# A change to a kernel

A Trainium2 kernel in Tile. Each change is traced through the code before it is run; then its result is given, and at the end why.

## The reference

~~~python
import numpy as np
import jax
import jax.numpy as jnp
def _softmax(x, axis=-1):
    return jax.nn.softmax(x, axis=axis)
def _gelu(x):
    return jax.nn.gelu(x, approximate=True)
def _silu(x):
    return jax.nn.silu(x)
def _sigmoid(x):
    return jax.nn.sigmoid(x)
def _layernorm(x, axis=-1, eps=1e-05):
    m = jnp.mean(x, axis=axis, keepdims=True)
    v = jnp.var(x, axis=axis, keepdims=True)
    return (x - m) / jnp.sqrt(v + eps)
def _scatter_add(tgt, idx, src, axis=0):
    return tgt.at[idx].add(src)
def _segment_sum(src, seg, n):
    return jax.ops.segment_sum(src, seg, n)
kernel_name = 'mk_sandwich_d1_jaxref_r4_da796e'
def setup_inputs(seed: int=0):
    np.random.seed(seed)
    _w = jnp.asarray
    def _L0_attn_setup():
        import jax, jax.numpy as jnp
        import numpy as np
        N_HEAD = 16
        N_EMBED = 512
        N_BLOCK = 512
        THETA = 10000.0
        def _rope_cos_sin(n_head, head_dim):
            freqs = THETA ** (-(jnp.arange(0, head_dim, 2, dtype=jnp.float32) / head_dim))
            t = jnp.arange(n_head, dtype=jnp.float32)
            ang = jnp.outer(t, freqs)
            return (jnp.cos(ang)[None, :, None, :], jnp.sin(ang)[None, :, None, :])
        def _apply_rope(x, cos, sin):
            B, H, T, hd = x.shape
            xp = x.reshape(B, H, T, hd // 2, 2)
            a, b = (xp[..., 0], xp[..., 1])
            out = jnp.stack([a * cos - b * sin, a * sin + b * cos], axis=-1)
            return out.reshape(B, H, T, hd)
        key = jax.random.key(seed)
        ks = jax.random.split(key, 5)
        E = N_EMBED
        x = jax.random.normal(ks[0], (2, 512, E), dtype=jnp.float32)
        s = 1.0 / np.sqrt(E)
        w_attn = jax.random.normal(ks[1], (E, 3 * E), dtype=jnp.float32) * s
        b_attn = jnp.zeros((3 * E,), dtype=jnp.float32)
        w_proj = jax.random.normal(ks[2], (E, E), dtype=jnp.float32) * s
        b_proj = jnp.zeros((E,), dtype=jnp.float32)
        return {'x': x, 'w_attn': w_attn, 'b_attn': b_attn, 'w_proj': w_proj, 'b_proj': b_proj}
    _L0_attn_in = _L0_attn_setup()
    def _L0_ffn_setup():
        import jax, jax.numpy as jnp
        import numpy as np
        EPS = 1e-06
        Q_B = 128.0
        def layer_norm(x):
            mean = jnp.mean(x, axis=-1, keepdims=True)
            var = jnp.var(x, axis=-1, keepdims=True)
            return (x - mean) / jnp.sqrt(var + EPS)
        def absmax_quant(x):
            gamma = jnp.max(jnp.abs(x), axis=-1, keepdims=True)
            x_hat = jnp.clip(x * Q_B / gamma, -Q_B + EPS, Q_B - EPS)
            return x_hat * gamma / Q_B
        def ternarize_weights(w):
            gamma = jnp.mean(jnp.abs(w))
            return jnp.sign(jnp.round(w / (gamma + EPS))) * gamma
        def bitlinear(x, w):
            xn = layer_norm(x)
            x_hat = xn + jax.lax.stop_gradient(absmax_quant(xn) - xn)
            w_hat = w + jax.lax.stop_gradient(ternarize_weights(w) - w)
            return jnp.einsum('bsd,od->bso', x_hat, w_hat)
        key = jax.random.key(seed)
        k1, k2, k3 = jax.random.split(key, 3)
        B, S, D = (4, 512, 512)
        x = jax.random.normal(k1, (B, S, D), dtype=jnp.float32)
        w_fc = jax.random.normal(k2, (4 * D, D), dtype=jnp.float32) / np.sqrt(D)
        w_proj = jax.random.normal(k3, (D, 4 * D), dtype=jnp.float32) / np.sqrt(4 * D)
        return {'x': x, 'w_fc': w_fc, 'w_proj': w_proj}
    _L0_ffn_in = _L0_ffn_setup()
    _d = {'L0_attn_x': _L0_attn_in['x'], 'L0_attn_w_attn': _L0_attn_in['w_attn'], 'L0_attn_b_attn': _L0_attn_in['b_attn'], 'L0_attn_w_proj': _L0_attn_in['w_proj'], 'L0_attn_b_proj': _L0_attn_in['b_proj'], 'L0_ffn_w_fc': _L0_ffn_in['w_fc'], 'L0_ffn_w_proj': _L0_ffn_in['w_proj']}
    _x0 = _d['L0_attn_x']
    _d['L0_attn_x'] = jax.random.normal(jax.random.fold_in(jax.random.key(seed), 1), (8, 512, 512), dtype=_x0.dtype)
    del _x0
    return _d
def reference(L0_attn_x, L0_attn_w_attn, L0_attn_b_attn, L0_attn_w_proj, L0_attn_b_proj, L0_ffn_w_fc, L0_ffn_w_proj):
    def _L0_attn_ref(x, w_attn, b_attn, w_proj, b_proj):
        import jax, jax.numpy as jnp
        import numpy as np
        N_HEAD = 16
        N_EMBED = 512
        N_BLOCK = 512
        THETA = 10000.0
        def _rope_cos_sin(n_head, head_dim):
            freqs = THETA ** (-(jnp.arange(0, head_dim, 2, dtype=jnp.float32) / head_dim))
            t = jnp.arange(n_head, dtype=jnp.float32)
            ang = jnp.outer(t, freqs)
            return (jnp.cos(ang)[None, :, None, :], jnp.sin(ang)[None, :, None, :])
        def _apply_rope(x, cos, sin):
            B, H, T, hd = x.shape
            xp = x.reshape(B, H, T, hd // 2, 2)
            a, b = (xp[..., 0], xp[..., 1])
            out = jnp.stack([a * cos - b * sin, a * sin + b * cos], axis=-1)
            return out.reshape(B, H, T, hd)
        B, T, E = x.shape
        H = N_HEAD
        hd = E // H
        qkv = x @ w_attn + b_attn
        q, k, v = jnp.split(qkv, 3, axis=-1)
        q = q.reshape(B, T, H, hd).transpose(0, 2, 1, 3)
        k = k.reshape(B, T, H, hd).transpose(0, 2, 1, 3)
        v = v.reshape(B, T, H, hd).transpose(0, 2, 1, 3)
        cos, sin = _rope_cos_sin(H, hd)
        q = _apply_rope(q, cos, sin)
        k = _apply_rope(k, cos, sin)
        scores = jnp.einsum('bhtd,bhsd->bhts', q, k)
        causal = jnp.tril(jnp.ones((T, T), dtype=bool))
        scores = jnp.where(causal[None, None], scores, jnp.float32(-jnp.inf))
        attn = jax.nn.softmax(scores, axis=-1) * E ** (-0.5)
        o = jnp.einsum('bhts,bhsd->bhtd', attn, v)
        o = o.transpose(0, 2, 1, 3).reshape(B, T, E)
        return o @ w_proj + b_proj
    def _L0_ffn_ref(x, w_fc, w_proj):
        import jax, jax.numpy as jnp
        import numpy as np
        EPS = 1e-06
        Q_B = 128.0
        def layer_norm(x):
            mean = jnp.mean(x, axis=-1, keepdims=True)
            var = jnp.var(x, axis=-1, keepdims=True)
            return (x - mean) / jnp.sqrt(var + EPS)
        def absmax_quant(x):
            gamma = jnp.max(jnp.abs(x), axis=-1, keepdims=True)
            x_hat = jnp.clip(x * Q_B / gamma, -Q_B + EPS, Q_B - EPS)
            return x_hat * gamma / Q_B
        def ternarize_weights(w):
            gamma = jnp.mean(jnp.abs(w))
            return jnp.sign(jnp.round(w / (gamma + EPS))) * gamma
        def bitlinear(x, w):
            xn = layer_norm(x)
            x_hat = xn + jax.lax.stop_gradient(absmax_quant(xn) - xn)
            w_hat = w + jax.lax.stop_gradient(ternarize_weights(w) - w)
            return jnp.einsum('bsd,od->bso', x_hat, w_hat)
        h = bitlinear(x, w_fc)
        h = jax.nn.gelu(h, approximate=False)
        return bitlinear(h, w_proj)
    x = L0_attn_x
    x = x + _layernorm(_L0_attn_ref(_layernorm(x, axis=-1), L0_attn_w_attn, L0_attn_b_attn, L0_attn_w_proj, L0_attn_b_proj), axis=-1)
    x = x + _layernorm(_L0_ffn_ref(_layernorm(x, axis=-1), L0_ffn_w_fc, L0_ffn_w_proj), axis=-1)
    return x
_drawn_inputs = setup_inputs
def setup_inputs(seed=0):
    import zlib
    import numpy as np
    out = dict(_drawn_inputs(seed))
    spreads = {'L0_attn_b_attn': (0.0, 0.1), 'L0_attn_b_proj': (0.0, 0.1)}
    factors = {}
    for name, (base, spread) in spreads.items():
        noise = np.random.default_rng([zlib.crc32(name.encode()), seed]).standard_normal(out[name].shape)
        drawn = base * np.exp(spread * noise) if base else spread * noise
        out[name] = jnp.asarray(drawn.astype(out[name].dtype))
    for name, factor in factors.items():
        out[name] = (out[name] * factor).astype(out[name].dtype)
    return out
~~~

## The kernel

This version passes the check below.

~~~python
from contextlib import ExitStack
import concourse.bass as bass
import concourse.tile as tile
from concourse import mybir
from concourse.bass import ts
from concourse.masks import make_causal_mask, make_identity
from concourse._compat import with_exitstack
F32 = mybir.dt.float32
F32R = mybir.dt.float32r
F16 = mybir.dt.float16
BF16 = mybir.dt.bfloat16
I32 = mybir.dt.int32
AF = mybir.ActivationFunctionType
ALU = mybir.AluOpType
AX = mybir.AxisListType
PSUM = bass.MemoryType.PSUM
DRAM = bass.MemoryType.DRAM
P = 128
N_HEAD = 16
HD = 32
THETA = 10000.0
EPS_LN = 1e-5
EPS_BIT = 1e-6
Q_B = 128.0
Q_S = 32768.0
MASKED = -float(2.0**100)
EXP_SHIFT = 5.5
KR = 3 * HD
KM = KR + 8
@with_exitstack
def block_kernel(
    ctx: ExitStack,
    tc: tile.TileContext,
    x: bass.AP,
    w_attn: bass.AP,
    b_attn: bass.AP,
    w_proj: bass.AP,
    b_proj: bass.AP,
    w_fcT: bass.AP,
    w_outT: bass.AP,
    rope: bass.AP,
    out: bass.AP,
):
    nc = tc.nc
    B, T, E = x.shape
    FF = w_fcT.shape[1]
    NT = T // P
    NE = E // P
    NF = FF // P
    NG = N_HEAD // 4
    const = ctx.enter_context(tc.tile_pool(name="const", bufs=1))
    dram = ctx.enter_context(tc.tile_pool(name="dram", bufs=1, space=DRAM))
    wp_ = ctx.enter_context(tc.tile_pool(name="wp_", bufs=3))
    xin = ctx.enter_context(tc.tile_pool(name="xin", bufs=2))
    x1p = ctx.enter_context(tc.tile_pool(name="x1p", bufs=5))
    act1 = ctx.enter_context(tc.tile_pool(name="act1", bufs=1))
    srcp = ctx.enter_context(tc.tile_pool(name="srcp", bufs=1))
    hp_ = ctx.enter_context(tc.tile_pool(name="hp", bufs=1))
    pp = ctx.enter_context(tc.tile_pool(name="pp", bufs=2))
    rowp = ctx.enter_context(tc.tile_pool(name="rowp", bufs=3))
    tp = ctx.enter_context(tc.tile_pool(name="tp", bufs=2))
    small = ctx.enter_context(tc.tile_pool(name="small", bufs=4))
    ps_sc = ctx.enter_context(tc.tile_pool(name="ps_sc", bufs=2, space=PSUM))
    ps_mm = ctx.enter_context(tc.tile_pool(name="ps_mm", bufs=3, space=PSUM))
    ps_o = ctx.enter_context(tc.tile_pool(name="ps_o", bufs=1, space=PSUM))
    def row_tile():
        return rowp.tile([P, 512], F32, tag="row", name="row")
    def mm_tile():
        return ps_mm.tile([P, 512], F32, tag="mm", name="mm")
    def sc_tile():
        return ps_sc.tile([P, 2, 512], F32, tag="sc", name="sc")
    def tiny(n=1, name="tiny"):
        return small.tile([P, n], F32, tag=f"{name}{n}", name=name)
    def f(ap):
        return ap.bitcast(F32)
    ident = const.tile([P, P], F32)
    make_identity(nc, ident)
    ident_b = const.tile([P, P], BF16)
    make_identity(nc, ident_b)
    mask_b = const.tile([P, P], BF16)
    make_causal_mask(nc, mask_b, mask_val=MASKED)
    ones = const.tile([P, P], F32)
    nc.gpsimd.memset(ones, 1.0)
    mhalf = const.tile([P, 1], F32)
    nc.gpsimd.memset(mhalf, -0.5)
    shift = const.tile([P, 1], F32)
    nc.gpsimd.memset(shift, EXP_SHIFT)
    def inv_sqrt(dst, var, eps):
        nc.gpsimd.tensor_scalar(dst, var, eps, None, ALU.add)
        nc.gpsimd.tensor_tensor(dst, dst, mhalf, ALU.pow)
    def stats(*rows):
        st = small.tile([P, 4, 6], F32, tag="st", name="st")
        mv = tiny(2, "mv")
        for j, r in enumerate(rows):
            nc.vector.bn_stats(st[:, j, :], r)
        nc.vector.bn_aggr(mv, st[:, : len(rows), :])
        return mv
    def split(dst_hi, dst_lo, src):
        nc.scalar.copy(dst_hi, src)
        nc.vector.tensor_tensor(dst_lo, src, f(dst_hi), ALU.subtract)
    def transpose4(rows):
        tr = mm_tile()
        for k in range(NE):
            nc.tensor.transpose(tr[:, ts(k, P)], rows[:, ts(k, P)], ident)
        return tr
    brow = hp_.tile([1, 2 * E], F32, tag="h", name="brow")
    nc.sync.dma_start(out=brow, in_=b_attn[None, : 2 * E])
    cs = const.tile([P, 2, E // 2], F32)
    nc.sync.dma_start(
        out=cs.rearrange("p a f -> p (a f)"),
        in_=rope.rearrange("a f -> (a f)").partition_broadcast(P),
    )
    def rotate(dst, w, c, s, eng):
        np_, n = w.shape[0], w.shape[1]
        wv = w.rearrange("p s (f two) -> p s f two", two=2)
        dv = dst.rearrange("p s (f two) -> p s f two", two=2)
        a, bb = wv[:, :, :, 0], wv[:, :, :, 1]
        m = w.shape[2] // 2
        c = c[:np_, None, :].to_broadcast([np_, n, m])
        s = s[:np_, None, :].to_broadcast([np_, n, m])
        t1, t2 = (
            rowp.tile([P, n, m], F32, tag="row", name=f"rope{k}") for k in range(2)
        )
        eng.tensor_tensor(t1[:np_], a, c, ALU.mult)
        eng.tensor_tensor(t2[:np_], bb, s, ALU.mult)
        eng.tensor_tensor(dv[:, :, :, 0], t1[:np_], t2[:np_], ALU.subtract)
        t3, t4 = (
            rowp.tile([P, n, m], F32, tag="row", name=f"rope{k}") for k in range(2)
        )
        eng.tensor_tensor(t3[:np_], a, s, ALU.mult)
        eng.tensor_tensor(t4[:np_], bb, c, ALU.mult)
        eng.tensor_tensor(dv[:, :, :, 1], t3[:np_], t4[:np_], ALU.add)
    brot = srcp.tile([1, 2, E], F32, tag="src", name="brot")
    rotate(
        brot, brow.rearrange("p (s f) -> p s f", s=2), cs[:, 0, :], cs[:, 1, :], nc.gpsimd
    )
    bqk_ps = mm_tile()
    for s in range(2):
        for g in range(NG):
            n = s * NG + g
            nc.tensor.matmul(
                bqk_ps[:, n : n + 1], brot[0:1, s, ts(g, P)], ones[0:1, 0:1], start=True, stop=True
            )
    bqk = const.tile([P, 2 * NG], F32)
    nc.vector.tensor_copy(bqk, bqk_ps[:, : 2 * NG])
    w_dram = {}
    def w_tile():
        return wp_.tile([P, 1024], F32R, tag="w", name="wt")
    def keep(key, wt):
        w_dram[key] = dram.tile([P, 1024], F32, tag=f"wd{key}", name="wd")
        nc.sync.dma_start(out=w_dram[key], in_=f(wt))
    def weights(key):
        wt = w_tile()
        nc.sync.dma_start(out=f(wt), in_=w_dram[key])
        return wt
    wr = w_attn.rearrange("(c p) f -> p c f", p=P)
    def qk_weights(b, s, g):
        key = f"{'qk'[s]}{g}"
        if b:
            wt = weights(key)
        else:
            w = x1p.tile([P, NE, P], F32, tag="x1", name="wraw")
            nc.sync.dma_start(out=w, in_=wr[:, :, s * E + g * P : s * E + (g + 1) * P])
            rot = x1p.tile([P, NE, P], F32, tag="x1", name="rot")
            at = slice(g * P // 2, (g + 1) * P // 2)
            rotate(rot, w, cs[:, 0, at], cs[:, 1, at], nc.gpsimd if s else nc.vector)
            rot = rot.rearrange("p c f -> p (c f)")
            wt = w_tile()
            nc.scalar.copy(wt[:, 0:512], rot)
            nc.vector.tensor_tensor(wt[:, 512:1024], rot, f(wt[:, 0:512]), ALU.subtract)
            keep(key, wt)
        return wt.rearrange("p (h k f) -> p h k f", h=2, k=NE)
    vs = const.tile([P, E], F32)
    bvs = const.tile([P, E], F32)
    vinv = const.tile([P, NE], F32)
    def v_scales():
        bv = row_tile()
        nc.sync.dma_start(out=bv, in_=b_attn[2 * E : 3 * E].partition_broadcast(P))
        wabs = hp_.tile([P, NE, E], F32, tag="h", name="wabs")
        nc.sync.dma_start(out=wabs, in_=wr[:, :, 2 * E : 3 * E])
        nc.scalar.activation(wabs, wabs, AF.Abs)
        tot = mm_tile()
        for k in range(NE):
            nc.tensor.matmul(tot, ones, wabs[:, k, :], start=(k == 0), stop=(k == NE - 1))
        ab = row_tile()
        nc.scalar.activation(ab, bv, AF.Abs)
        bnd = row_tile()
        nc.vector.scalar_tensor_tensor(
            bnd, tot, float(E) ** 0.5 * 1.001, ab, ALU.mult, ALU.add
        )
        nc.vector.tensor_scalar(bnd, bnd, 2.0**-40, 2.0**80, ALU.max, ALU.min)
        ex = row_tile()
        nc.vector.tensor_scalar(
            ex.bitcast(I32), bnd.bitcast(I32), 0x7F800000, None, ALU.bitwise_and
        )
        nc.vector.reciprocal(vs, ex)
        nc.vector.tensor_scalar(vs, vs, 2.0**14, None, ALU.mult)
        nc.vector.tensor_tensor(bvs, bv, vs, ALU.mult)
        inv = row_tile()
        nc.vector.tensor_scalar(inv, ex, 2.0**-14, None, ALU.mult)
        vi = mm_tile()
        for k in range(NE):
            nc.tensor.matmul(
                vi[:, k : k + 1], inv[0:1, ts(k, P)], ones[0:1, 0:1], start=True, stop=True
            )
        nc.vector.tensor_copy(vinv, vi[:, :NE])
    def v_weights(b, half):
        keys = [f"v{half}{h}" for h in range(2)]
        if b:
            wts = [weights(key) for key in keys]
        else:
            if half == 0:
                v_scales()
            w = hp_.tile([P, NE, 256], F32, tag="h", name="wraw")
            at = slice(half * 256, (half + 1) * 256)
            nc.sync.dma_start(out=w, in_=wr[:, :, 2 * E + half * 256 : 2 * E + (half + 1) * 256])
            nc.vector.tensor_tensor(
                w, w, vs[:, None, at].to_broadcast([P, NE, 256]), ALU.mult
            )
            w = w.rearrange("p c f -> p (c f)")
            wts = [w_tile() for _ in range(2)]
            nc.scalar.copy(wts[0], w)
            nc.vector.tensor_tensor(wts[1], w, f(wts[0]), ALU.subtract)
            for key, wt in zip(keys, wts):
                keep(key, wt)
        return [wt.rearrange("p (k f) -> p k f", k=NE) for wt in wts]
    bp_bc = const.tile([P, E], F32)
    nc.sync.dma_start(out=bp_bc, in_=b_proj.partition_broadcast(P))
    wph = const.tile([P, NE, E], F32R)
    wpl = const.tile([P, NE, E], F32R)
    def proj_weights():
        raw = hp_.tile([P, NE, E], F32, tag="h", name="wpraw")
        nc.sync.dma_start(out=raw, in_=w_proj.rearrange("(c p) f -> p c f", p=P))
        for k in range(NE):
            nc.vector.tensor_scalar(raw[:, k, :], raw[:, k, :], vinv[:, k : k + 1], None, ALU.mult)
        nc.scalar.copy(wph, raw)
        nc.vector.tensor_tensor(wpl, raw, f(wph), ALU.subtract)
    wfc = const.tile([P, NE, FF], BF16)
    wout = const.tile([P, NF, E], BF16)
    def ternarize(src, dst, n):
        dst = dst.rearrange("p c f -> p (c f)")
        total = dst.shape[1]
        piece = 2048
        nump = total // piece
        per = piece // src.shape[2] if src.shape[2] < piece else 1
        def load(i):
            t = hp_.tile([P, piece], F32, tag="h", name="tw")
            nc.sync.dma_start(
                out=t.rearrange("p (c f) -> p c f", c=per), in_=src[:, i * per : (i + 1) * per, :]
            )
            return t
        sums = const.tile([P, nump], F32, tag=f"tsum{n}", name="tsum")
        for i in range(nump):
            t = load(i)
            nc.scalar.activation(t, t, AF.Abs, accum_out=sums[:, i : i + 1])
        psum = const.tile([P, 1], F32, tag=f"tps{n}", name="tps")
        nc.vector.tensor_reduce(psum, sums, AX.X, ALU.add)
        tot = mm_tile()
        nc.tensor.matmul(tot[:, 0:1], ones, psum, start=True, stop=True)
        inv_n = 1.0 / (P * total)
        half = const.tile([P, 1], F32, tag=f"thalf{n}", name="thalf")
        nhalf = const.tile([P, 1], F32, tag=f"tnhalf{n}", name="tnhalf")
        gq = const.tile([P, 1], F32, tag=f"tgq{n}", name="tgq")
        nc.vector.tensor_scalar(half, tot[:, 0:1], inv_n, EPS_BIT, ALU.mult, ALU.add)
        nc.vector.tensor_scalar(half, half, 0.5, None, ALU.mult)
        nc.vector.tensor_scalar(nhalf, half, -1.0, None, ALU.mult)
        nc.vector.tensor_scalar(gq, tot[:, 0:1], inv_n, 1.0 / Q_S, ALU.mult, ALU.mult)
        for i in range(nump):
            t = load(i)
            for j in range(2):
                neg = hp_.tile([P, piece // 2], BF16, tag="junk", name="neg")
                tj = t[:, ts(j, piece // 2)]
                nc.vector.tensor_scalar(neg, tj, nhalf, None, ALU.is_lt)
                nc.vector.scalar_tensor_tensor(
                    dst[:, ts(2 * i + j, piece // 2)], tj, half, neg, ALU.is_gt, ALU.subtract
                )
        return gq
    NST = 3
    stacks = [const.tile([KM, 2, 2, T], F32R, tag=f"st{n}", name="st") for n in range(NST)]
    for st in stacks:
        for j in range(2):
            nc.gpsimd.memset(f(st[KR:KM, j, 1, :]), 1.0)
    nmxs = [const.tile([P, NT * 17], F32R, tag=f"nmx{n}", name="nmx") for n in range(2)]
    for t in nmxs:
        nc.gpsimd.memset(f(t), 0.0)
    NV = 5
    vts = [const.tile([P, N_HEAD, 2 * HD + 1], F16, tag=f"vt{n}", name="vt") for n in range(NV)]
    for t in vts:
        nc.gpsimd.memset(t[:, :, 2 * HD : 2 * HD + 1], 1.0)
    def prepare_x(b):
        xT = [act1.tile([P, NE, T], F32R, tag=f"xT{h}", name="xT") for h in range(2)]
        for c in range(NT):
            xc = xin.tile([P, E], F32, tag="x", name="xc")
            nc.sync.dma_start(out=xc, in_=x[b, ts(c, P), :])
            mv = stats(xc)
            r, nm = tiny(name="r"), tiny(name="nm")
            inv_sqrt(r, mv[:, 1:2], EPS_LN)
            nc.gpsimd.tensor_scalar(nm, mv[:, 0:1], -1.0, None, ALU.mult)
            xn = row_tile()
            nc.gpsimd.tensor_scalar(xn, xc, nm, r, ALU.add, ALU.mult)
            tr = transpose4(xn).rearrange("p (k t) -> p k t", t=P)
            split(xT[0][:, :, ts(c, P)], xT[1][:, :, ts(c, P)], tr)
            yield
        return xT
    PASSES = ((0, 0), (1, 0), (0, 1))
    def values(b, xT, vt):
        for half in range(2):
            w = v_weights(b, half)
            for c in range(NT):
                ps = mm_tile()
                n = 0
                for hw, hx in PASSES:
                    for k in range(NE):
                        nc.tensor.matmul(
                            ps[:, :256],
                            xT[hx][:, k, ts(c, P)],
                            w[hw][:, k, :],
                            start=(n == 0),
                            stop=(n == 3 * NE - 1),
                        )
                        n += 1
                v = rowp.tile([P, 8, HD], F32, tag="v", name="v", bufs=2)
                nc.vector.tensor_tensor(
                    v,
                    ps[:, :256].rearrange("p (h d) -> p h d", d=HD),
                    bvs[:, ts(half, 256)].rearrange("p (h d) -> p h d", d=HD),
                    ALU.add,
                )
                hi = vt[c][:, ts(half, 8), 0:HD]
                nc.vector.tensor_copy(hi, v)
                nc.gpsimd.tensor_tensor(vt[c][:, ts(half, 8), HD : 2 * HD], v, hi, ALU.subtract)
                yield
    def queries_keys(b, g, xT, sts):
        src = srcp.tile([P, 4, T], F32R, tag="src", name="src")
        for s in range(2):
            w = qk_weights(b, s, g)
            ps = mm_tile()
            n = 0
            for hw, hx in PASSES:
                for k in range(NE):
                    nc.tensor.matmul(
                        ps, w[:, hw, k, :], xT[hx][:, k, :], start=(n == 0), stop=(n == 3 * NE - 1)
                    )
                    n += 1
            bias = bqk[:, s * NG + g : s * NG + g + 1]
            hi, lo = (src[:, 1, :], src[:, 0, :]) if s == 0 else (src[:, 2, :], src[:, 3, :])
            nc.scalar.activation(hi, ps, AF.Identity, bias=bias)
            nc.vector.scalar_tensor_tensor(lo, ps, bias, f(hi), ALU.add, ALU.subtract)
            yield
        for j in range(4):
            st = sts[j // 2]
            rows = slice(j * HD, (j + 1) * HD)
            for n, sl in enumerate((slice(1, 3), slice(1, 4, 2), slice(0, 3, 2))):
                nc.sync.dma_start(out=f(st[ts(n, HD), j % 2, :, :]), in_=f(src[rows, sl, :]))
    def maxima(st, nmx):
        nm = small.tile([P, NT, 2], F32, tag="nmax", name="nmax")
        for i in range(NT):
            n = (i + 1) * P
            sc = sc_tile()
            for j in range(2):
                nc.tensor.matmul(
                    sc[:, j, : max(n, 256)],
                    st[0:KR, j, 0, ts(i, P)],
                    st[0:KR, j, 1, : max(n, 256)],
                    start=True,
                    stop=False,
                )
                nc.tensor.matmul(sc[:, j, ts(i, P)], ident_b, mask_b, start=False, stop=True)
            nc.vector.tensor_reduce(nm[:, i, :], sc[:, :, :n], AX.X, ALU.max, negate=True)
            yield
        v = nmx.rearrange("p (i s) -> p i s", s=17)
        hi, lo = v[:, :, 0:9:8], v[:, :, 4:13:8]
        nc.vector.tensor_copy(hi, nm)
        nc.vector.tensor_tensor(lo, nm, f(hi), ALU.subtract)
        tr = mm_tile()
        for i in range(NT):
            nc.tensor.transpose(tr[:16, ts(i, P)], f(nmx[:, ts(i, 16)]), ident)
        mt = srcp.tile([16, T], F32R, tag="mt", name="mt", bufs=2)
        nc.scalar.copy(mt, tr[:16, :])
        for j in range(2):
            nc.sync.dma_start(out=f(st[KR:KM, j, 0, :]), in_=f(mt[8 * j : 8 * j + 8, :]))
        yield
    def probabilities(st):
        halves = []
        b_ps = None
        def exps(ps, shape):
            p = pp.tile([P, *shape], F32, tag="p", name="p")
            hi = pp.tile([P, *shape], F16, tag="ph", name="ph", bufs=4)
            lo = pp.tile([P, *shape], F16, tag="pl", name="pl", bufs=4)
            nc.scalar.activation(p, ps, AF.Exp, bias=shift)
            nc.vector.tensor_copy(hi, p)
            nc.gpsimd.tensor_tensor(lo, p, hi, ALU.subtract)
            return hi, lo
        def key_block(dst, j, c, q0):
            nc.tensor.matmul(
                dst, st[:, j, 1, ts(c, P)], st[:, j, 0, q0 * P :], start=True, stop=False
            )
        for j in range(2):
            ps = sc_tile()
            for c in range(2):
                key_block(ps[:, c, : T - c * P], j, c, c)
                nc.tensor.matmul(ps[:, c, :P], mask_b, ident_b, start=False, stop=True)
            flat = ps.rearrange("p c q -> p (c q)")
            halves.append(exps(flat[:, : 7 * P], [7 * P]))
            yield
        ps = sc_tile()
        for j in range(2):
            key_block(ps[:, j, : 2 * P], j, 3, 2)
            nc.tensor.matmul(ps[:, j, P : 2 * P], mask_b, ident_b, start=False, stop=True)
            key_block(ps[:, j, 2 * P :], j, 2, 2)
            nc.tensor.matmul(ps[:, j, 2 * P : 3 * P], mask_b, ident_b, start=False, stop=True)
        halves.append(exps(ps[:, :, P:], [2, 3 * P]))
        yield
        return halves
    def weighted(h0, halves, vt, on):
        for j in range(2):
            h = h0 + j
            o = ps_o.tile([P, NT, 2 * HD + 1], F32, tag="o", name="o")
            for i in range(NT):
                blocks = []
                for c in range(i + 1):
                    for half in range(2):
                        if c < 2:
                            t = halves[j][half]
                            at = i * P if c == 0 else (3 + i) * P
                        else:
                            t = halves[2][half][:, j, :]
                            at = 0 if c == 3 else (i - 1) * P
                        blocks.append((t[:, at : at + P], vt[c][:, h, :]))
                for n, (pt, v) in enumerate(blocks):
                    nc.tensor.matmul(
                        o[:, i, :], pt, v, start=(n == 0), stop=(n == len(blocks) - 1)
                    )
            rs = tiny(NT, "rs")
            nc.vector.reciprocal(rs, o[:, :, 2 * HD])
            os_ = small.tile([P, NT, HD], F32, tag="os", name="os", bufs=2)
            nc.vector.tensor_reduce(
                os_,
                o[:, :, : 2 * HD].rearrange("p i (a d) -> p i d a", a=2),
                AX.X,
                ALU.add,
            )
            nc.vector.scalar_tensor_tensor(
                on[:, :, ts(h, HD)],
                os_,
                float(E) ** -0.5,
                rs[:, :, None].to_broadcast([P, NT, HD]),
                ALU.mult,
                ALU.mult,
            )
            yield
    def norm_coeffs(mv, scale=None):
        nm, r = tiny(name="nm"), tiny(name="r")
        nc.gpsimd.tensor_scalar(nm, mv[:, 0:1], -1.0, None, ALU.mult)
        if scale is None:
            inv_sqrt(r, mv[:, 1:2], EPS_LN)
        else:
            nc.gpsimd.tensor_scalar(r, mv[:, 1:2], scale, scale, ALU.mult, ALU.mult)
            inv_sqrt(r, r, EPS_LN)
            nc.gpsimd.tensor_scalar(r, r, scale, None, ALU.mult)
        return nm, r
    def project(b, i, on):
        tr = transpose4(on[:, i, :]).rearrange("p (k t) -> p k t", t=P)
        oT = [tp.tile([P, NE, P], F32R, tag=f"oT{h}", name="oT", bufs=1) for h in range(2)]
        split(oT[0], oT[1], tr)
        yield
        ps = mm_tile()
        n = 0
        for w, o in ((wph, oT[0]), (wpl, oT[0]), (wph, oT[1])):
            for k in range(NE):
                nc.tensor.matmul(ps, o[:, k, :], w[:, k, :], start=(n == 0), stop=(n == 3 * NE - 1))
                n += 1
        y = row_tile()
        nc.vector.tensor_tensor(y, ps, bp_bc, ALU.add)
        nm, r = norm_coeffs(stats(y))
        nc.gpsimd.tensor_scalar(y, y, nm, r, ALU.add, ALU.mult)
        x1 = x1p.tile([P, E], F32, tag="x1", name="x1")
        nc.sync.dma_start(out=x1, in_=x[b, ts(i, P), :])
        nc.gpsimd.tensor_tensor(x1, x1, y, ALU.add)
        yield
        return x1
    def quantised_T(rows, top):
        s = tiny(name="qs")
        nc.vector.reciprocal(s, top)
        nc.gpsimd.tensor_scalar(s, s, Q_S, None, ALU.mult)
        nc.vector.tensor_scalar(rows, rows, s, Q_S, ALU.mult, ALU.min)
        for o in range(rows.shape[1] // 512):
            tr = transpose4(rows[:, ts(o, 512)]).rearrange("p (k t) -> p k t", t=P)
            hT = [tp.tile([P, NE, P], F16, tag=f"hT{h}", name="hT") for h in range(2)]
            nc.scalar.copy(hT[0], tr)
            nc.vector.scalar_tensor_tensor(hT[1], tr, -Q_S, hT[0], ALU.max, ALU.subtract)
            yield hT
    def feed_forward(b, c, x1):
        mv = stats(x1)
        nm = tiny(name="nm")
        nc.gpsimd.tensor_scalar(nm, mv[:, 0:1], -1.0, None, ALU.mult)
        xs = row_tile()
        nc.gpsimd.tensor_scalar(xs, x1, nm, 1.0, ALU.add, ALU.mult)
        top = tiny(name="top")
        nc.vector.tensor_reduce(top, xs, AX.X, ALU.max, apply_absolute_value=True)
        r1, v2, sc = tiny(name="r1"), tiny(name="v2"), tiny(name="fsc")
        inv_sqrt(r1, mv[:, 1:2], EPS_LN)
        nc.gpsimd.tensor_scalar(v2, mv[:, 1:2], r1, r1, ALU.mult, ALU.mult)
        inv_sqrt(v2, v2, EPS_BIT)
        nc.gpsimd.tensor_scalar(sc, top, r1, v2, ALU.mult, ALU.mult)
        nc.gpsimd.tensor_scalar(sc, sc, gq_fc, None, ALU.mult)
        (xsT,) = list(quantised_T(xs, top))
        yield
        h = hp_.tile([P, FF], F32, tag="h", name="h")
        hsum = tiny(2, "hsum")
        for o2 in range(2):
            ps = sc_tile()
            for o1 in range(2):
                o = 2 * o2 + o1
                for n in range(2 * NE):
                    nc.tensor.matmul(
                        ps[:, o1, :],
                        xsT[n % 2][:, n // 2, :],
                        wfc[:, n // 2, ts(o, 512)],
                        start=(n == 0),
                        stop=(n == 2 * NE - 1),
                    )
            nc.scalar.activation(
                h[:, ts(o2, 1024)],
                ps.rearrange("p a f -> p (a f)"),
                AF.Gelu,
                scale=sc,
                accum_out=hsum[:, o2 : o2 + 1],
            )
            yield
        nm = tiny(name="hnm")
        nc.vector.tensor_scalar(nm, hsum[:, 0:1], hsum[:, 1:2], -1.0 / FF, ALU.add, ALU.mult)
        hsq = tiny(2, "hsq")
        for o2 in range(2):
            nc.gpsimd.tensor_scalar(h[:, ts(o2, 1024)], h[:, ts(o2, 1024)], nm, 1.0, ALU.add, ALU.mult)
        for o2 in range(2):
            junk = hp_.tile([P, 1024], BF16, tag="junk", name="junk")
            nc.scalar.activation(
                junk, h[:, ts(o2, 1024)], AF.Square, accum_out=hsq[:, o2 : o2 + 1]
            )
        top = tiny(name="htop")
        nc.vector.tensor_reduce(top, h, AX.X, ALU.max, apply_absolute_value=True)
        r, sc = tiny(name="hr"), tiny(name="hsc")
        nc.gpsimd.tensor_scalar(r, hsq[:, 0:1], hsq[:, 1:2], 1.0 / FF, ALU.add, ALU.mult)
        inv_sqrt(r, r, EPS_BIT)
        nc.gpsimd.tensor_scalar(sc, top, r, gq_out, ALU.mult, ALU.mult)
        yield
        ps = ps_o.tile([P, E], F32, tag="o", name="y")
        for o, hT in enumerate(quantised_T(h, top)):
            for n in range(2 * NE):
                k = n // 2
                nc.tensor.matmul(
                    ps,
                    hT[n % 2][:, k, :],
                    wout[:, o * NE + k, :],
                    start=(o == 0 and n == 0),
                    stop=(o == 3 and n == 2 * NE - 1),
                )
            yield
        nm, r = norm_coeffs(stats(ps), sc)
        y = row_tile()
        nc.vector.tensor_scalar(y, ps, nm, r, ALU.add, ALU.mult)
        nc.gpsimd.tensor_tensor(y, y, x1, ALU.add)
        nc.sync.dma_start(out=out[b, ts(c, P), :], in_=y)
        yield
    def drain(gen):
        r = None
        while True:
            try:
                next(gen)
            except StopIteration as s:
                return s.value
    pair_no = [0]
    for b in range(B):
        xT = drain(prepare_x(b))
        vt = [vts[(b * NT + c) % NV] for c in range(NT)]
        drain(values(b, xT, vt))
        if b == 0:
            proj_weights()
            gq_fc = ternarize(w_fcT.rearrange("(c p) f -> p c f", p=P), wfc, 0)
            gq_out = ternarize(w_outT.rearrange("(c p) f -> p c f", p=P), wout, 1)
        on = act1.tile([P, NT, E], F32, tag="on", name="on")
        for g in range(NG):
            sts = [stacks[(pair_no[0] + n) % NST] for n in range(2)]
            drain(queries_keys(b, g, xT, sts))
            for p in range(2):
                n = pair_no[0]
                pair_no[0] += 1
                drain(maxima(sts[p], nmxs[n % 2]))
                halves = drain(probabilities(sts[p]))
                drain(weighted(4 * g + 2 * p, halves, vt, on))
        x1s = [drain(project(b, i, on)) for i in range(NT)]
        for c in range(NT):
            drain(feed_forward(b, c, x1s[c]))
def kernel(
    L0_attn_x,
    L0_attn_w_attn,
    L0_attn_b_attn,
    L0_attn_w_proj,
    L0_attn_b_proj,
    L0_ffn_w_fc,
    L0_ffn_w_proj,
):
    import concourse.bacc as bacc
    import numpy as np
    from concourse.bass_utils import run_bass_kernel_spmd
    freqs = np.float32(THETA) ** -(np.arange(0, HD, 2, dtype=np.float32) / np.float32(HD))
    angles = np.outer(np.arange(N_HEAD, dtype=np.float32), freqs).reshape(-1)
    rope = np.stack([np.cos(angles), np.sin(angles)]).astype(np.float32)
    given = {
        "x": np.asarray(L0_attn_x),
        "w_attn": np.asarray(L0_attn_w_attn),
        "b_attn": np.asarray(L0_attn_b_attn),
        "w_proj": np.asarray(L0_attn_w_proj),
        "b_proj": np.asarray(L0_attn_b_proj),
        "w_fcT": np.asarray(L0_ffn_w_fc).T,
        "w_outT": np.asarray(L0_ffn_w_proj).T,
        "rope": rope,
    }
    nc = bacc.Bacc("TRN2", target_bir_lowering=False, num_devices=1)
    arrays, args = {}, []
    for name, a in given.items():
        a = np.ascontiguousarray(a)
        arrays[f"in_{name}"] = a
        args.append(
            nc.dram_tensor(
                f"in_{name}", a.shape, mybir.dt.from_np(a.dtype), kind="ExternalInput"
            ).ap()
        )
    args.append(nc.dram_tensor("out", given["x"].shape, F32, kind="ExternalOutput").ap())
    with tile.TileContext(nc) as tc:
        block_kernel(tc, *args)
    r = run_bass_kernel_spmd(nc, [arrays], core_ids=[0])
    return r.results[0]["out"]
~~~

## The check

Each version is built for the chip and then run in the instruction-level simulator with its race detector on. The run must end, and the outputs must be finite and agree with the reference within bounds. A version can fail by a data race, a semaphore race, a deadlock, NaN or inf, wrong values, a read of memory that it has not written, or a refusal by the build. The simulator fills memory that was never written with NaN and refuses most reads of bytes that still belong to an earlier tile. Tile gives a tile its slot at its first write; tiles of one tag take their slots in the order in which the code first writes them, while other ready work may be reordered; a deadlock over slots is found when the kernel is built.

## Change 1, to the kernel above

~~~diff
--- before.py
+++ after.py
@@ -48,16 +48,16 @@
     NE = E // P
     NF = FF // P
     NG = N_HEAD // 4
+    NPAIR = N_HEAD // 2
     const = ctx.enter_context(tc.tile_pool(name="const", bufs=1))
     dram = ctx.enter_context(tc.tile_pool(name="dram", bufs=1, space=DRAM))
     wp_ = ctx.enter_context(tc.tile_pool(name="wp_", bufs=3))
-    xin = ctx.enter_context(tc.tile_pool(name="xin", bufs=2))
     x1p = ctx.enter_context(tc.tile_pool(name="x1p", bufs=5))
     act1 = ctx.enter_context(tc.tile_pool(name="act1", bufs=1))
     srcp = ctx.enter_context(tc.tile_pool(name="srcp", bufs=1))
     hp_ = ctx.enter_context(tc.tile_pool(name="hp", bufs=1))
     pp = ctx.enter_context(tc.tile_pool(name="pp", bufs=2))
-    rowp = ctx.enter_context(tc.tile_pool(name="rowp", bufs=3))
+    rowp = ctx.enter_context(tc.tile_pool(name="rowp", bufs=4))
     tp = ctx.enter_context(tc.tile_pool(name="tp", bufs=2))
     small = ctx.enter_context(tc.tile_pool(name="small", bufs=4))
     ps_sc = ctx.enter_context(tc.tile_pool(name="ps_sc", bufs=2, space=PSUM))
@@ -105,7 +105,7 @@
         return tr
     brow = hp_.tile([1, 2 * E], F32, tag="h", name="brow")
     nc.sync.dma_start(out=brow, in_=b_attn[None, : 2 * E])
-    cs = const.tile([P, 2, E // 2], F32)
+    cs = x1p.tile([P, 2, E // 2], F32, tag="x1", name="cs")
     nc.sync.dma_start(
         out=cs.rearrange("p a f -> p (a f)"),
         in_=rope.rearrange("a f -> (a f)").partition_broadcast(P),
@@ -170,7 +170,7 @@
             nc.vector.tensor_tensor(wt[:, 512:1024], rot, f(wt[:, 0:512]), ALU.subtract)
             keep(key, wt)
         return wt.rearrange("p (h k f) -> p h k f", h=2, k=NE)
-    vs = const.tile([P, E], F32)
+    vs = x1p.tile([P, E], F32, tag="x1", name="vs")
     bvs = const.tile([P, E], F32)
     vinv = const.tile([P, NE], F32)
     def v_scales():
@@ -237,6 +237,7 @@
         nc.vector.tensor_tensor(wpl, raw, f(wph), ALU.subtract)
     wfc = const.tile([P, NE, FF], BF16)
     wout = const.tile([P, NF, E], BF16)
+    gqs = {}
     def ternarize(src, dst, n):
         dst = dst.rearrange("p c f -> p (c f)")
         total = dst.shape[1]
@@ -253,6 +254,7 @@
         for i in range(nump):
             t = load(i)
             nc.scalar.activation(t, t, AF.Abs, accum_out=sums[:, i : i + 1])
+            yield
         psum = const.tile([P, 1], F32, tag=f"tps{n}", name="tps")
         nc.vector.tensor_reduce(psum, sums, AX.X, ALU.add)
         tot = mm_tile()
@@ -265,6 +267,7 @@
         nc.vector.tensor_scalar(half, half, 0.5, None, ALU.mult)
         nc.vector.tensor_scalar(nhalf, half, -1.0, None, ALU.mult)
         nc.vector.tensor_scalar(gq, tot[:, 0:1], inv_n, 1.0 / Q_S, ALU.mult, ALU.mult)
+        gqs[n] = gq
         for i in range(nump):
             t = load(i)
             for j in range(2):
@@ -274,7 +277,7 @@
                 nc.vector.scalar_tensor_tensor(
                     dst[:, ts(2 * i + j, piece // 2)], tj, half, neg, ALU.is_gt, ALU.subtract
                 )
-        return gq
+            yield
     NST = 3
     stacks = [const.tile([KM, 2, 2, T], F32R, tag=f"st{n}", name="st") for n in range(NST)]
     for st in stacks:
@@ -283,14 +286,15 @@
     nmxs = [const.tile([P, NT * 17], F32R, tag=f"nmx{n}", name="nmx") for n in range(2)]
     for t in nmxs:
         nc.gpsimd.memset(f(t), 0.0)
-    NV = 5
-    vts = [const.tile([P, N_HEAD, 2 * HD + 1], F16, tag=f"vt{n}", name="vt") for n in range(NV)]
+    vts = [
+        const.tile([P, N_HEAD // 2, 2 * HD + 1], F16, tag=f"vt{n}", name="vt") for n in range(2 * NT)
+    ]
     for t in vts:
         nc.gpsimd.memset(t[:, :, 2 * HD : 2 * HD + 1], 1.0)
     def prepare_x(b):
-        xT = [act1.tile([P, NE, T], F32R, tag=f"xT{h}", name="xT") for h in range(2)]
+        xT = xTs[b] = [act1.tile([P, NE, T], F32R, tag=f"xT{h}", name="xT") for h in range(2)]
         for c in range(NT):
-            xc = xin.tile([P, E], F32, tag="x", name="xc")
+            xc = row_tile()
             nc.sync.dma_start(out=xc, in_=x[b, ts(c, P), :])
             mv = stats(xc)
             r, nm = tiny(name="r"), tiny(name="nm")
@@ -301,12 +305,12 @@
             tr = transpose4(xn).rearrange("p (k t) -> p k t", t=P)
             split(xT[0][:, :, ts(c, P)], xT[1][:, :, ts(c, P)], tr)
             yield
-        return xT
     PASSES = ((0, 0), (1, 0), (0, 1))
-    def values(b, xT, vt):
-        for half in range(2):
+    def values(b, half):
+            xT = xTs[b]
             w = v_weights(b, half)
             for c in range(NT):
+                vt = vts[half * NT + c]
                 ps = mm_tile()
                 n = 0
                 for hw, hx in PASSES:
@@ -326,11 +330,12 @@
                     bvs[:, ts(half, 256)].rearrange("p (h d) -> p h d", d=HD),
                     ALU.add,
                 )
-                hi = vt[c][:, ts(half, 8), 0:HD]
+                hi = vt[:, :, 0:HD]
                 nc.vector.tensor_copy(hi, v)
-                nc.gpsimd.tensor_tensor(vt[c][:, ts(half, 8), HD : 2 * HD], v, hi, ALU.subtract)
+                nc.gpsimd.tensor_tensor(vt[:, :, HD : 2 * HD], v, hi, ALU.subtract)
                 yield
-    def queries_keys(b, g, xT, sts):
+    def queries_keys(b, g):
+        xT = xTs[b]
         src = srcp.tile([P, 4, T], F32R, tag="src", name="src")
         for s in range(2):
             w = qk_weights(b, s, g)
@@ -347,12 +352,16 @@
             nc.scalar.activation(hi, ps, AF.Identity, bias=bias)
             nc.vector.scalar_tensor_tensor(lo, ps, bias, f(hi), ALU.add, ALU.subtract)
             yield
-        for j in range(4):
-            st = sts[j // 2]
-            rows = slice(j * HD, (j + 1) * HD)
+        srcs[b * NPAIR + 2 * g] = srcs[b * NPAIR + 2 * g + 1] = src
+    def stack(u):
+        st, src = stacks[u % NST], srcs.pop(u)
+        for j in range(2):
+            rows = slice((u % 2 * 2 + j) * HD, (u % 2 * 2 + j + 1) * HD)
             for n, sl in enumerate((slice(1, 3), slice(1, 4, 2), slice(0, 3, 2))):
-                nc.sync.dma_start(out=f(st[ts(n, HD), j % 2, :, :]), in_=f(src[rows, sl, :]))
-    def maxima(st, nmx):
+                nc.sync.dma_start(out=f(st[ts(n, HD), j, :, :]), in_=f(src[rows, sl, :]))
+        yield
+    def maxima(u):
+        st, nmx = stacks[u % NST], nmxs[u % 2]
         nm = small.tile([P, NT, 2], F32, tag="nmax", name="nmax")
         for i in range(NT):
             n = (i + 1) * P
@@ -380,9 +389,9 @@
         for j in range(2):
             nc.sync.dma_start(out=f(st[KR:KM, j, 0, :]), in_=f(mt[8 * j : 8 * j + 8, :]))
         yield
-    def probabilities(st):
-        halves = []
-        b_ps = None
+    def probabilities(u):
+        st = stacks[u % NST]
+        halves = probs[u] = []
         def exps(ps, shape):
             p = pp.tile([P, *shape], F32, tag="p", name="p")
             hi = pp.tile([P, *shape], F16, tag="ph", name="ph", bufs=4)
@@ -411,10 +420,15 @@
             nc.tensor.matmul(ps[:, j, 2 * P : 3 * P], mask_b, ident_b, start=False, stop=True)
         halves.append(exps(ps[:, :, P:], [2, 3 * P]))
         yield
-        return halves
-    def weighted(h0, halves, vt, on):
+    def weighted(u):
+        b, p = divmod(u, NPAIR)
+        halves = probs.pop(u)
+        if p % 2 == 0:
+            ons[b, p // 2] = act1.tile([P, NT, P], F32, tag="on", name="on")
+        on = ons[b, p // 2]
+        vt = vts[p // 4 * NT : (p // 4 + 1) * NT]
         for j in range(2):
-            h = h0 + j
+            h = (2 * p + j) % 8
             o = ps_o.tile([P, NT, 2 * HD + 1], F32, tag="o", name="o")
             for i in range(NT):
                 blocks = []
@@ -441,7 +455,7 @@
                 ALU.add,
             )
             nc.vector.scalar_tensor_tensor(
-                on[:, :, ts(h, HD)],
+                on[:, :, ts(h % 4, HD)],
                 os_,
                 float(E) ** -0.5,
                 rs[:, :, None].to_broadcast([P, NT, HD]),
@@ -449,6 +463,14 @@
                 ALU.mult,
             )
             yield
+    def gather(b, g):
+        on = ons.pop((b, g))
+        tr = mm_tile()
+        for i in range(NT):
+            nc.tensor.transpose(tr[:, ts(i, P)], on[:, i, :], ident)
+        oT = oTs[b, g] = [act1.tile([P, T], F32R, tag=f"oT{g}{h}", name="oT") for h in range(2)]
+        split(oT[0], oT[1], tr)
+        yield
     def norm_coeffs(mv, scale=None):
         nm, r = tiny(name="nm"), tiny(name="r")
         nc.gpsimd.tensor_scalar(nm, mv[:, 0:1], -1.0, None, ALU.mult)
@@ -459,16 +481,18 @@
             inv_sqrt(r, r, EPS_LN)
             nc.gpsimd.tensor_scalar(r, r, scale, None, ALU.mult)
         return nm, r
-    def project(b, i, on):
-        tr = transpose4(on[:, i, :]).rearrange("p (k t) -> p k t", t=P)
-        oT = [tp.tile([P, NE, P], F32R, tag=f"oT{h}", name="oT", bufs=1) for h in range(2)]
-        split(oT[0], oT[1], tr)
-        yield
+    def project(b, i):
         ps = mm_tile()
         n = 0
-        for w, o in ((wph, oT[0]), (wpl, oT[0]), (wph, oT[1])):
+        for w, half in ((wph, 0), (wpl, 0), (wph, 1)):
             for k in range(NE):
-                nc.tensor.matmul(ps, o[:, k, :], w[:, k, :], start=(n == 0), stop=(n == 3 * NE - 1))
+                nc.tensor.matmul(
+                    ps,
+                    oTs[b, k][half][:, ts(i, P)],
+                    w[:, k, :],
+                    start=(n == 0),
+                    stop=(n == 3 * NE - 1),
+                )
                 n += 1
         y = row_tile()
         nc.vector.tensor_tensor(y, ps, bp_bc, ALU.add)
@@ -477,8 +501,8 @@
         x1 = x1p.tile([P, E], F32, tag="x1", name="x1")
         nc.sync.dma_start(out=x1, in_=x[b, ts(i, P), :])
         nc.gpsimd.tensor_tensor(x1, x1, y, ALU.add)
-        yield
-        return x1
+        x1s[b, i] = x1
+        yield
     def quantised_T(rows, top):
         s = tiny(name="qs")
         nc.vector.reciprocal(s, top)
@@ -490,7 +514,8 @@
             nc.scalar.copy(hT[0], tr)
             nc.vector.scalar_tensor_tensor(hT[1], tr, -Q_S, hT[0], ALU.max, ALU.subtract)
             yield hT
-    def feed_forward(b, c, x1):
+    def feed_forward(b, c):
+        x1 = x1s.pop((b, c))
         mv = stats(x1)
         nm = tiny(name="nm")
         nc.gpsimd.tensor_scalar(nm, mv[:, 0:1], -1.0, None, ALU.mult)
@@ -503,7 +528,7 @@
         nc.gpsimd.tensor_scalar(v2, mv[:, 1:2], r1, r1, ALU.mult, ALU.mult)
         inv_sqrt(v2, v2, EPS_BIT)
         nc.gpsimd.tensor_scalar(sc, top, r1, v2, ALU.mult, ALU.mult)
-        nc.gpsimd.tensor_scalar(sc, sc, gq_fc, None, ALU.mult)
+        nc.gpsimd.tensor_scalar(sc, sc, gqs[0], None, ALU.mult)
         (xsT,) = list(quantised_T(xs, top))
         yield
         h = hp_.tile([P, FF], F32, tag="h", name="h")
@@ -543,7 +568,7 @@
         r, sc = tiny(name="hr"), tiny(name="hsc")
         nc.gpsimd.tensor_scalar(r, hsq[:, 0:1], hsq[:, 1:2], 1.0 / FF, ALU.add, ALU.mult)
         inv_sqrt(r, r, EPS_BIT)
-        nc.gpsimd.tensor_scalar(sc, top, r, gq_out, ALU.mult, ALU.mult)
+        nc.gpsimd.tensor_scalar(sc, top, r, gqs[1], ALU.mult, ALU.mult)
         yield
         ps = ps_o.tile([P, E], F32, tag="o", name="y")
         for o, hT in enumerate(quantised_T(h, top)):
@@ -563,35 +588,72 @@
         nc.gpsimd.tensor_tensor(y, y, x1, ALU.add)
         nc.sync.dma_start(out=out[b, ts(c, P), :], in_=y)
         yield
-    def drain(gen):
-        r = None
-        while True:
+    def merge(*threads):
+        left = [[0, n, list(gens)] for n, gens in threads if n]
+        while left:
+            t = min(left, key=lambda t: (t[0] + 0.5) / t[1])
+            while t[2]:
+                try:
+                    next(t[2][0])
+                    t[0] += 1
+                    break
+                except StopIteration:
+                    t[2].pop(0)
+            else:
+                left.remove(t)
+    def part(gen, n):
+        for _ in range(n):
             try:
                 next(gen)
-            except StopIteration as s:
-                return s.value
-    pair_no = [0]
-    for b in range(B):
-        xT = drain(prepare_x(b))
-        vt = [vts[(b * NT + c) % NV] for c in range(NT)]
-        drain(values(b, xT, vt))
-        if b == 0:
-            proj_weights()
-            gq_fc = ternarize(w_fcT.rearrange("(c p) f -> p c f", p=P), wfc, 0)
-            gq_out = ternarize(w_outT.rearrange("(c p) f -> p c f", p=P), wout, 1)
-        on = act1.tile([P, NT, E], F32, tag="on", name="on")
-        for g in range(NG):
-            sts = [stacks[(pair_no[0] + n) % NST] for n in range(2)]
-            drain(queries_keys(b, g, xT, sts))
-            for p in range(2):
-                n = pair_no[0]
-                pair_no[0] += 1
-                drain(maxima(sts[p], nmxs[n % 2]))
-                halves = drain(probabilities(sts[p]))
-                drain(weighted(4 * g + 2 * p, halves, vt, on))
-        x1s = [drain(project(b, i, on)) for i in range(NT)]
-        for c in range(NT):
-            drain(feed_forward(b, c, x1s[c]))
+            except StopIteration:
+                return
+            yield
+    def run(*gens):
+        merge((1, gens))
+    xTs, srcs, probs, ons, oTs, x1s = {}, {}, {}, {}, {}, {}
+    NU = B * NPAIR
+    run(prepare_x(0), queries_keys(0, 0), stack(0), stack(1), values(0, 0))
+    proj_weights()
+    run(maxima(0))
+    for u in range(NU + NPAIR + 2):
+        b, p = divmod(u, NPAIR)
+        threads = []
+        if u + 1 < NU:
+            threads.append((5, [maxima(u + 1)]))
+        if u < NU:
+            threads.append((3, [probabilities(u)]))
+        if 1 <= u <= NU:
+            pb, pp_ = divmod(u - 1, NPAIR)
+            threads.append((3, [weighted(u - 1)] + ([gather(pb, pp_ // 2)] if pp_ % 2 else [])))
+        prep = []
+        if b < B:
+            if p % 2 == 0 and p < 6:
+                prep += [queries_keys(b, p // 2 + 1), stack(u + 2)]
+            if p == 3:
+                prep.append(values(b, 1))
+        if b + 1 < B:
+            if p == 5:
+                prep.append(prepare_x(b + 1))
+            if p == 6:
+                prep += [queries_keys(b + 1, 0), stack(u + 2)]
+            if p == 7:
+                prep.append(values(b + 1, 0))
+        if p % 2 and u + 2 < NU:
+            prep.insert(0, stack(u + 2))
+        if p == 1 and 0 < b <= B:
+            prep += [project(b - 1, i) for i in range(NT)]
+        threads.append((4, prep))
+        if u < 4:
+            if u % 2 == 0:
+                w3 = (w_fcT, w_outT)[u // 2].rearrange("(c p) f -> p c f", p=P)
+                ternary = ternarize(w3, (wfc, wout)[u // 2], u // 2)
+            threads.append((4, [part(ternary, 4)]))
+        if u >= NPAIR + 2:
+            fb, n = divmod(u - NPAIR - 2, NPAIR)
+            if n % 2 == 0:
+                ffn = feed_forward(fb, n // 2)
+            threads.append((5, [part(ffn, 5)]))
+        merge(*threads)
 def kernel(
     L0_attn_x,
     L0_attn_w_attn,
~~~

### Trace

1. Hunks, in order.
- Pools: `xin` (2 slots of 2 KiB) goes, `rowp` goes from 3 to 4 slots, and `NPAIR` = 8.
- `cs` and `vs` move from `const` to tag "x1" (5 slots).
- `ternarize` becomes a generator and fills `gqs`.
- `vts` becomes 8 tiles of 8 heads, indexed `half * NT + c`.
- `prepare_x` uses row slots. `values` takes one half, and `queries_keys` records `srcs`.
- `stack(u)` copies one pair into `stacks[u % NST]`. `maxima` and `probabilities` index by `u`.
- `weighted` writes a 2 KiB `on` per group. `gather` transposes it into `oT{g}{h}`, which `project` reads.
- `feed_forward` pops `x1s`. `merge`, `part` and a 74-trip loop replace the draining.

2. Space. Per partition: `xin` -4096, `rowp` +2048, `cs` and `vs` -4096, `on` 8192 to 2048 is -6144, `oT` 4096 to 8 × 2048 is +12288. These sum to 0. `vts` falls from 5 × 2080 to 8 × 1040. PSUM pools are unchanged. No growth.

3. Tag "x1". First writes in code order are `cs`, then `w`, `rot`, `w`, `rot` in `queries_keys(0, 0)`, then `vs` in `values(0, 0)`. The sixth, `vs`, waits for the first `w`, whose readers are all earlier. After that `cs` and `vs` hold two slots, leaving three for `w`/`rot`. `vs` is last read by `v_weights(0, 1)` at u=3, `cs` by `queries_keys(0, 3)` at u=4. The first `x1` comes at u=9. At u=17, `project(1, 0..3)` wants four slots while `feed_forward(0, 3)` still holds one: 4 + 1 = 5, which fits.

4. Tag "row". `rotate` needs four at most. In `v_scales`, `bv`, `ab`, `bnd`, `ex` are four, and `inv` follows the last read of `ab`. Does any row live over a yield? `xc`/`xn`, the two `y` and `xs` are each written and last read inside one step. None does.

5. `src`, one slot. Start: `queries_keys(0,0)`, `stack(0)`, `stack(1)`. u=0: `queries_keys(0,1)`, `stack(2)`; u=1: `stack(3)`; u=2: `queries_keys(0,2)`, `stack(4)`. Each new `src` follows both stacks of the last. At u=6, `queries_keys(1,0)` sets keys 8 and 9; `stack(8)` comes the same trip, `stack(9)` at u=7. In the last batch p=5 gives `stack(63)`, and p=6, p=7 add none because `b + 1 < B` and `u + 2 < NU` fail. Every `pop` finds its key.

6. `stacks`, three. In trip u, `stack(u+2)` writes index (u-1)%3, last read by `probabilities(u-1)` one trip earlier. `maxima(u+1)` uses `stack(u+1)`, from trip u-1. `probabilities(u)` reads rows 96:104 written by `maxima(u)` in trip u-1. The ones rows are written only by the memset. These are ordinary tile accesses in the right code order, so their waits are generated.

7. `xT` and `vts`. `prepare_x(b+1)` at p=5 follows `values(b,1)` (p=3) and `queries_keys(b,3)` (p=4). `values(b+1,0)` at p=7 overwrites `vts[0:4]`, last read by pair 3 at p=4. `values(b,1)` at p=3 overwrites `vts[4:8]`, last read by pair 7 of b-1 at p=0, and is first needed at p=5. Head `(2 * p + j) % 8` with `p // 4 * NT` selects the right half.

8. `on` and `oT`. Pairs 0 and 1 fill columns `ts(h % 4, HD)` 0 to 3, all 128. `gather` then transposes [tokens, features] to [features, tokens], so `oTs[b, k][half][:, ts(i, P)]` is a legal stationary operand against row block k of `w_proj`. `gather(0,3)` is at u=8, `project(0, i)` at u=9, and `gather(1,0)` reuses `oT0*` at u=10. Order holds.

9. Generator counts. `ternarize` has 4 + 4 yields over two trips of `part(..., 4)`; `gqs[0]` and `gqs[1]` exist by u=3. `feed_forward` yields 1 + 2 + 1 + 4 + 1 = 9 times against two parts of 5, so it finishes. u=10 gives fb=0; u=73 gives fb=7, n=7. `project(7, i)` is at u=65, before u=66. An empty `prep` is removed by `merge`.

10. "h", one slot. `tw`, `wraw` and `wpraw` are each consumed inside a step, and `h` crosses yields only from u=10, when weights come from DRAM tiles. No clash.

11. Bank "o", one slot: can `y` and `weighted` wait on each other? In an even trip the feed-forward keys are 0.1, 0.3, 0.5, 0.7, 0.9 and the weighted/gather keys 0.167, 0.5, 0.833, so `y` is first written at 0.9, after both `o` tiles and `gather`. In the odd trip the chunks o=1, 2, 3 and the end run at 0.1, 0.3, 0.5, 0.7, while `weighted` j=0 is written in code at 0.167. That `o` must wait for `y`, whose last readers come later in code. A cycle needs `y`'s rest to depend on `weighted`.

12. Following step 11: the rest of `y` needs tags "mm", "hT*", "st", "mv2", "nm1", "r1", "qs1" and "row". On odd trips there is no `gather`, so no "mm" tile waits on `weighted`. `maxima` takes its "mm" at 0.9, after `y`'s last. Prep (`stack`, `project`, `values`, `prepare_x`) reads results of earlier trips.

13. `probabilities` in that odd trip: "ph" has four slots, three held for the waiting `weighted`, one taken by the first block. The second `hi` waits, but its `p` has a slot, so its "sc" bank is released; the third block's `p` takes the first's slot. "sc" and "p" do not feed `y`. So `y` finishes as other ready work, releases the bank, and `weighted` runs. The price is a delay.

14. Accumulation of `y` over several steps: its bank is its own while it lives, so the zero region of another group's first matmul (the PSUM page of the Trainium skill: one bank times the written quadrants) cannot clear its bits. `o` writes only after the release.

15. Engines: `gather` puts the PSUM read on ScalarE and VectorE through `split`; GpSimd gets no PSUM operand.

16. Weighing: the riskiest new access is the single "o" bank shared by a `y` that spans two trips and by `weighted`. What closes it is that `gather` is added only `if pp_ % 2`, on the even trips, ahead of `y`'s first write, so nothing `y` needs is queued behind the blocked `o`. No other step leaves a fault; the forecast is a pass, with a slot deadlock as the main residual risk.

Verdict before the run: it passes the check (chance of passing: 80 in 100).

### Result

The version passed the check.

## Why change 1 passed

A near version produced NaN or inf:

~~~text
NonfiniteError: the PE array's copy of I-707's weights has 1 nonfinite elements, 0.006103515625%
~~~

From that version to this one:

~~~diff
--- before.py
+++ after.py
@@ -337,6 +337,4 @@
     def queries_keys(b, g):
         xT = xTs[b]
-        n0 = b * NPAIR + 2 * g
-        sts = [stacks[(n0 + j) % NST] for j in range(2)]
         src = srcp.tile([P, 4, T], F32R, tag="src", name="src")
         for s in range(2):
@@ -355,9 +353,12 @@
             nc.vector.scalar_tensor_tensor(lo, ps, bias, f(hi), ALU.add, ALU.subtract)
             yield
-        for j in range(4):
-            st = sts[j // 2]
-            rows = slice(j * HD, (j + 1) * HD)
+        srcs[b * NPAIR + 2 * g] = srcs[b * NPAIR + 2 * g + 1] = src
+    def stack(u):
+        st, src = stacks[u % NST], srcs.pop(u)
+        for j in range(2):
+            rows = slice((u % 2 * 2 + j) * HD, (u % 2 * 2 + j + 1) * HD)
             for n, sl in enumerate((slice(1, 3), slice(1, 4, 2), slice(0, 3, 2))):
-                nc.sync.dma_start(out=f(st[ts(n, HD), j % 2, :, :]), in_=f(src[rows, sl, :]))
+                nc.sync.dma_start(out=f(st[ts(n, HD), j, :, :]), in_=f(src[rows, sl, :]))
+        yield
     def maxima(u):
         st, nmx = stacks[u % NST], nmxs[u % 2]
@@ -610,7 +611,7 @@
     def run(*gens):
         merge((1, gens))
-    xTs, probs, ons, oTs, x1s = {}, {}, {}, {}, {}
+    xTs, srcs, probs, ons, oTs, x1s = {}, {}, {}, {}, {}, {}
     NU = B * NPAIR
-    run(prepare_x(0), queries_keys(0, 0), values(0, 0))
+    run(prepare_x(0), queries_keys(0, 0), stack(0), stack(1), values(0, 0))
     proj_weights()
     run(maxima(0))
@@ -628,5 +629,5 @@
         if b < B:
             if p % 2 == 0 and p < 6:
-                prep.append(queries_keys(b, p // 2 + 1))
+                prep += [queries_keys(b, p // 2 + 1), stack(u + 2)]
             if p == 3:
                 prep.append(values(b, 1))
@@ -635,7 +636,9 @@
                 prep.append(prepare_x(b + 1))
             if p == 6:
-                prep.append(queries_keys(b + 1, 0))
+                prep += [queries_keys(b + 1, 0), stack(u + 2)]
             if p == 7:
                 prep.append(values(b + 1, 0))
+        if p % 2 and u + 2 < NU:
+            prep.insert(0, stack(u + 2))
         if p == 1 and 0 < b <= B:
             prep += [project(b - 1, i) for i in range(NT)]
~~~

The place most easily broken is the reuse of three `stacks` by interleaved pairs. In the near version the message's elements come to 1 of 16384, a 128 by 128 operand, which fits `halves[...]` read as `pt` in `weighted` (likely; the message gives no source line).

There `queries_keys` filled both pairs' stacks at once. In trip u=0 it fills pairs 2 and 3, stacks 2 and 3 % 3 = 0. Prep's merge keys are 0.125, 0.375, 0.625, so those DMAs stand in the code at 0.625. `probabilities(0)` stands at 0.167, 0.5, 0.833, so its last block reads stack 0 with pair 3's queries and keys but pair 0's maxima in rows `KR:KM`. Exp of a score minus the wrong maximum can overflow the F16 `hi`.

Now `stack(u + 2)` writes one pair per trip, index (u-1) % 3, whose last reader `probabilities(u - 1)` stands in the previous trip; pair u+3 waits for the next trip. The rule is Tile's own: it keeps conflicting accesses to a tile (a write and a read or write of the same bytes) in the order written, so a write placed before a read is what that read gets. The original kernel had the same DMAs over both stacks, but `drain` finished each pair's `probabilities` before the next `queries_keys`.

On a chip. No chip run of this version is shown, and a pass in the simulator leaves that open.

The trace in hindsight. The deciding step is 6: `stack(u+2)` takes index (u-1)%3, "last read by `probabilities(u-1)` one trip earlier". Recounted, it holds for u=1 to 61; at u=0 the stack written, index 2, has no earlier reader.

One slip, in step 12: "the rest of `y` needs tags "mm", "hT*", "st", "mv2", "nm1", "r1", "qs1" and "row"". `qs1` is used only when `quantised_T` first runs, for chunk o=0 in the even trip; the later chunks take no such tile. The conclusion stands.

Step 16 puts the greatest risk in the "o" bank; the near version's run shows the one that broke was the stack reuse, which step 6 had closed. The pass settles, for the build and the simulator, the slot doubts of steps 3, 4, 11 and 13.

To carry over. When generators that share a small ring of persistent tiles are interleaved, place each refill and each read by its merge key, and check that the index refilled in a trip is not one still to be read later in that same trip.
